# A change to a kernel

A Trainium2 kernel in raw Bass. Each change is traced through the code before it is run; then its result is given, and at the end why.

## The inputs

From the reference program:

~~~python
kernel_name = 'mk_adj_resnorm_d4_adj_r2_6e0825'
~~~

The reference program's inputs, by name, type and shape:

~~~text
x: float32 [8, 1024, 64]
adj: float32 [1024, 1024]
L0_gnn_H: float32 [1024, 64]
L0_gnn_W: float32 [64, 64]
L0_gnn_W_ind: float32 [64, 64]
L0_gnn_a_node: float32 [64]
L0_gnn_a_gn: float32 [64]
L0_gnn_a_ge: float32 [64]
L0_gnn_fcW: float32 [64, 128]
L0_gnn_fcb: float32 [128]
L0_gnn_av: float32 [128]
L1_gnn_Wh: float32 [8, 64, 128]
L1_gnn_bh: float32 [8, 128]
L1_gnn_W_out: float32 [1024, 64]
L1_gnn_b_out: float32 [64]
L2_gnn_intervention_value: float32 [1, 64]
L2_gnn_W1: float32 [64, 128]
L2_gnn_b1: float32 [64]
L2_gnn_W2: float32 [64, 64]
L2_gnn_b2: float32 [64]
L3_gnn_W: float32 [64, 64]
L3_gnn_a: float32 [128]
~~~

## The kernel

This version passes the check below. Parts that the changes do not touch are left out, as marked.

~~~python
from contextlib import ExitStack
import numpy as np
import concourse.bass as bass
from concourse import mybir
F32 = mybir.dt.float32
F16 = mybir.dt.float16
BF16 = mybir.dt.bfloat16
I32 = mybir.dt.int32
ACT = mybir.ActivationFunctionType
ALU = mybir.AluOpType
AX = mybir.AxisListType
P = 128
B, N, D = 8, 1024, 64
NT = N // P
HEADS, HID = 8, 128
E = 64
HALF = 512
NEG = -1.0e30
LOWEST = -3.0e38
SPLIT = 4096.0
# ... lines 21 to 23 left out
FREE = 1
# ... lines 25 to 27 left out
    def sb(self, name, shape, dt=F32):
        return self.ctx.enter_context(self.nc.sbuf_tensor(self.tag + name, shape, dt))
    def ps(self, name, shape, dt=F32):
        return self.ctx.enter_context(self.nc.psum_tensor(self.tag + name, shape, dt))
    def sem(self, name):
        if not self.sems:
            self.ctx.callback(self.clear)
        self.sems.append(self.nc.alloc_semaphore(self.tag + name))
        return self.sems[-1]
# ... lines 37 to 39 left out
def cols(i, width=P):
    return slice(i * width, (i + 1) * width)
def apart(eng, c):
    eng.sem_inc(c["passed"], 1)
# ... lines 44 to 63 left out
            def _(sp):
                for dst, src in pairs:
                    sp.dma_start(dst, src).then_inc(loaded, 16)
                sp.wait_ge(loaded, 16 * len(pairs))
def layer_norm(nc, X, tag, pairs=(), out=None):
# ... lines 69 to 77 left out
        S = {k: m.sem("ln_" + k + tag) for k in ("sum", "mean", "centred", "centred_pool", "squared", "square_sum",
                                                 "var", "std", "rstd", "done", "done_pool", "stored")}
# ... lines 80 to 170 left out
        ones = m.sb("ones0", [P, P])
# ... lines 172 to 193 left out
        def each_lane(eng, steps, ahead=()):
# ... lines 195 to 209 left out
        S = {k: m.sem("l0_" + k) for k in (
            "projected", "projected_n", "projected_c", "projected_g", "ht_copied", "slope", "lrelu", "h_copied", "masked", "nmax", "alpha_exp", "alpha_inv", "alpha", "alphaT_ps",
            "alphaT", "agg_ps", "agg", "agg_exp", "agg_relu", "he", "edge_ps", "q", "Tse", "beta_t", "beta32",
            "beta_hi", "beta", "se_ps", "c_lg", "c_max", "c_sub", "c_exp", "c_sum", "c_inv", "c_ready",
            "cT_ps", "batch")}
# ... lines 215 to 465 left out
                    dve.tensor_scalar(out=st["neg"][:, t, :], in0=adj[:, t % 2, :], scalar1=0.0, scalar2=NEG,
                                      op0=ALU.is_equal, op1=ALU.mult).then_inc(deg_part, 1)
# ... lines 468 to 504 left out
def l0_edges(nc, st, gT, y):
    J = E // 2
    RING = 4
# ... lines 508 to 517 left out
        psA = m.ps("psA", [D, N])
        sel = m.sem("sel_step")
        c_loaded = [m.sem(f"edge_c_loaded{k}") for k in range(RING)]
        S = {k: m.sem("edge_" + k) for k in ("beta", "v", "relu", "exp", "elu", "y", "summed", "g")}
# ... lines 522 to 678 left out
        S = {k: m.sem("comb_" + k) for k in ("ind", "g", "tr", "indT", "fc1", "fc2", "tanh1", "tanh2", "t", "diff", "w", "w1",
                                             "gN", "d", "d2", "d3", "x")}
# ... lines 681 to 688 left out
            def _(sp):
                sp.dma_start(X[:, :, :, :], w["x"]).then_inc(x_loaded, 16)
# ... lines 691 to 772 left out
def layer0(nc, w, c, X):
    with ExitStack() as ctx:
# ... lines 775 to 787 left out
        st["crows"] = nc.dram_tensor("coef_rows", [B * E, N], F32).ap()
# ... lines 789 to 802 left out
        S = {k: m.sem("l1p_" + k) for k in ("x_hi", "x_lo", "m_ps", "m_abs", "m_max", "pow2", "inv", "scale", "ms",
                                            "m_hi", "m_lo", "mask", "xt_ps", "xt_act", "xt_dve")}
# ... lines 805 to 825 left out
                dve.tensor_copy(tab[:, :, BIAS], bh[:, :]).then_inc(S["scale"], 1)
# ... lines 827 to 847 left out
            def _(pool):
                pool.memset(st["H2"][:, :, :, :], 0.0).then_inc(S["mask"], 1)
                pool.wait_ge(S["m_abs"], 2)
                pool.partition_all_reduce(top[:, 1, :], top[:, 0, :], P, bass.bass_isa.ReduceOp.max)\
                    .then_inc(S["m_max"], 1)
# ... lines 853 to 867 left out
            def _(act):
                act.wait_ge(S["m_ps"], 1)
                act.activation(Ms[:, :, :], psM[:, :, :], ACT.Abs).then_inc(S["m_abs"], 1)
                for b in range(B):
                    act.wait_ge(S["xt_ps"], b + 1)
                    act.activation(st["XT1"][D:P, b, :], psX[b % 2][0:D, :], ACT.Copy).then_inc(S["xt_act"], 1)
                    act.activation(st["XT1"][0:D, b, :], psX[b % 2][0:D, :], ACT.Copy).then_inc(S["xt_act"], 1)
def l1_heads(nc, c, st):
    U = B * HEADS
    RING = 4
    with ExitStack() as ctx:
        m = Mem(nc, ctx)
        XT1, XT2, XP, M12, H2, tab = (st[k] for k in ("XT1", "XT2", "XP", "M12", "H2", "tab"))
        neg = c["neg"]
# ... lines 882 to 885 left out
        Z = m.sb("Z1", [P, RING, N])
        Hn = m.sb("Hn1", [P, RING, N], F16)
        Ln = m.sb("Ln1", [P, RING, N], F16)
        mx = m.sb("mx1", [P, RING])
        nb = m.sb("nb1", [P, RING])
        rs = [m.sb(f"rs{q}", [P, NT]) for q in range(2)]
        rinv = m.sb("rinv", [P, 4])
# ... lines 893 to 896 left out
        OT = m.sb("OT", [P, HALF])
        yb = m.sb("yb", [P, HALF])
        yr = m.sb("yr", [P, HALF])
        psS = [m.ps(f"psS{i}", [P, N]) for i in range(2)]
        psA = m.ps("psAtt", [P, HALF])
# ... lines 902 to 905 left out
        S = {k: m.sem("l1_" + k) for k in (
            "scales", "weights", "g_ps", "g_hi", "g_lo", "gt_ps", "gt", "scores", "masked", "bias", "exps", "hi", "lo",
            "o_ps", "rinv32", "rinv_hi", "rinv", "r_ps", "r_copied", "o_scaled", "y_ps", "y_biased", "y", "h2_ps", "h2")}
# ... lines 909 to 914 left out
        def phases(eng, unit):
            unit(0, 0, first=True)
            unit(1, 1, second=True)
            with eng.Fori(1, U // 2 - 1) as i:
                unit(2 * i, 0)
                unit(2 * i + 1, 1)
            unit(U - 2, 0)
            unit(U - 1, 1, last=True)
        with nc.Block() as block:
# ... lines 924 to 937 left out
                def unit(u, q, first=False, second=False, last=False):
                    for t in range(NT):
                        turn(u, t, first)
# ... lines 941 to 958 left out
                def unit(u, q, first=False, second=False, last=False):
                    for t in range(NT):
                        low(u, t, first)
                        if t == 2 and not last:
                            stage_scales(u + 1, 1 - q, first)
                        if t == 3:
                            stage_weights(u, q, first or second)
# ... lines 966 to 993 left out
                def attend(u, half, j0):
                    b, _ = bh(u)
                    for j in range(j0, j0 + 4):
                        pe.matmul(psA[:, :], XP[:, j, b, :], EH[half][:, j, :], start=(j == 0), stop=False)
                        last = pe.matmul(psA[:, :], XP[:, j, b, :], EL[half][:, j, :], start=False, stop=(j == NT - 1))
                    if j0:
                        last.then_inc(S["o_ps"], 1)
# ... lines 1001 to 1070 left out
            def _(act):
                def exps(u, q, t):
                    r = t % RING
                    act.wait_ge(S["bias"], NT * u + t + 1)
                    act.activation(Z[:, r, :], Z[:, r, :], ACT.Exp, bias=nb[:, r:r + 1], scale=TS[q][:, 0:1],
                                   accum_out=rs[q][:, t:t + 1]).then_inc(S["exps"], 1)
# ... lines 1077 to 1083 left out
                def g_high(u):
                    act.wait_ge(S["g_ps"], u + 1)
                    act.activation(gg[:, :, 0:D], psG[:, :].rearrange("p (t f) -> p t f", f=D), ACT.Copy,
                                   scale=1.0 / SPLIT).then_inc(S["g_hi"], 1)
# ... lines 1088 to 1100 left out
                def unit(u, q, first=False, second=False, last=False):
                    for t in range(NT):
                        new = ahead(u, q, t, last)
                        if new:
                            exps(*new)
                            high(new[0], new[2], first and t < 2)
                        if t == 1 and not last:
                            g_high(u + 1)
                        behind(u, q, t, first, second)
# ... lines 1110 to 1117 left out
            def _(dve):
                def mask(u, q, t, early=False):
# ... lines 1120 to 1124 left out
                    dve.tensor_tensor_reduce(out=Z[:, r, :], in0=psS[t % 2][:, :], in1=neg[:, t, :], scale=1.0,
                                             scalar=LOWEST, op0=ALU.add, op1=ALU.max,
                                             accum_out=mx[:, r:r + 1]).then_inc(S["masked"], 1)
                def bias(u, q, t):
                    r = t % RING
                    if t == 0:
                        dve.wait_ge(S["scales"], u + 1)
                    dve.wait_ge(S["masked"], NT * u + t + 1)
                    dve.tensor_scalar(out=nb[:, r:r + 1], in0=mx[:, r:r + 1], scalar1=TS[q][:, 1:2], scalar2=LN_PEAK,
                                      op0=ALU.mult, op1=ALU.add).then_inc(S["bias"], 1)
# ... lines 1135 to 1159 left out
                def scale(i, early=False):
# ... lines 1161 to 1194 left out
                def unit(u, q, first=False, second=False, last=False):
                    for t in range(NT):
                        new = ahead(u, q, t, last)
# ... lines 1198 to 1218 left out
def l1_output(nc, c, X, H2, bout):
    with ExitStack() as ctx:
        m = Mem(nc, ctx, "out_")
        neg, ident = c["neg"], c["ident"]
        Z = m.sb("Z", [P, 4, N])
# ... lines 1224 to 1230 left out
            def _(act):
                h = H2[:, :, :, :].rearrange("p (k t) b f -> p k (t b f)", k=4)
                for k in range(4):
                    act.activation(Z[:, k, :], h[:, k, :], ACT.Abs).then_inc(absd, 1)
            @block.gpsimd
            def _(pool):
                pool.wait_ge(part_max, 5)
                pool.partition_all_reduce(top[:, 1:2], top[:, 0:1], P, bass.bass_isa.ReduceOp.max).then_inc(all_max, 1)
# ... lines 1239 to 1268 left out
        mx = m.sb("mx", [P, 4])
        nb = m.sb("nb", [P, 4])
        rs = [m.sb(f"rs{q}", [P, NT]) for q in range(2)]
        rinv = m.sb("rinv", [P, 4])
        EH = [m.sb(f"EH{k}", [P, NT, HALF], F16) for k in range(2)]
        EL = [m.sb(f"EL{k}", [P, NT, HALF], F16) for k in range(2)]
        OT = m.sb("OT", [P, HALF])
        o1, o2, o3 = (m.sb(k, [P, 4, D]) for k in ("o1", "o2", "o3"))
        psS = [m.ps(f"psS{i}", [P, N]) for i in range(2)]
        psE = [m.ps(f"psE{i}", [P, HALF]) for i in range(2)]
        psA = m.ps("psA", [P, HALF])
        psB = m.ps("psB", [P, HALF])
        psB16 = psB[:, :].bitcast(F16)
        S = {k: m.sem(k) for k in (
            "h_hi", "h_lo", "xt_ps", "xt", "xg", "scores", "masked", "bias", "exps", "transposed", "hi", "lo",
            "o_ps", "ot", "on_ps", "rinv", "o1", "o2", "o3", "x")}
        def phases(eng, unit):
            unit(0, 0, first=True)
            with eng.Fori(0, B // 2 - 1) as i:
                unit(2 * i + 1, 1)
                unit(2 * i + 2, 0)
            unit(B - 1, 1, last=True)
        with nc.Block() as block:
# ... lines 1292 to 1297 left out
                def unit(b, q, first=False, last=False):
                    if not first:
                        add_x(2 * b - 2, b - 1, 0)
                        add_x(2 * b - 1, b - 1, 1)
# ... lines 1302 to 1306 left out
            def _(pe):
                def turn(b, q):
                    pe.wait_ge(S["h_lo"], b + 1)
                    for t in range(NT):
                        last = pe.transpose(psB16[:, cols(t)], HP[q][:, t, :], c["ident16"][:, :])
                    last.then_inc(S["xt_ps"], 1)
# ... lines 1313 to 1318 left out
                def attend(q, half, j0):
                    for j in range(j0, j0 + 4):
                        pe.matmul(psA[:, :], HP[q][:, j, :], EH[half][:, j, :], start=(j == 0), stop=False)
                        last = pe.matmul(psA[:, :], HP[q][:, j, :], EL[half][:, j, :], start=False, stop=(j == NT - 1))
                    if j0:
                        last.then_inc(S["o_ps"], 1)
# ... lines 1325 to 1329 left out
                def unit(b, q, first=False, last=False):
                    for t in range(NT):
# ... lines 1332 to 1341 left out
                        for k in range(2):
                            if not (first and t == 0):
                                pe.wait_ge(S["lo"], 2 * g - 1 + k)
                            for j in range(4):
                                end = pe.transpose(psE[k][:, cols(j)], Z[:, t % 4, cols(4 * k + j)], ident[:, :])
# ... lines 1347 to 1386 left out
            def _(act):
# ... lines 1388 to 1390 left out
                def exps(b, q, t):
                    act.wait_ge(S["bias"], NT * b + t + 1)
                    act.activation(Z[:, t % 4, :], Z[:, t % 4, :], ACT.Exp, bias=nb[:, t % 4:t % 4 + 1],
                                   scale=sc[:, 2:3], accum_out=rs[q][:, t:t + 1]).then_inc(S["exps"], 1)
# ... lines 1395 to 1426 left out
            def _(dve):
# ... lines 1428 to 1440 left out
                def mask(b, q, t):
                    g = NT * b + t
                    dve.wait_ge(S["scores"], g + 1)
                    apart(dve, c)
                    dve.tensor_tensor_reduce(out=Z[:, t % 4, :], in0=psS[t % 2][:, :], in1=neg[:, t, :], scale=1.0,
                                             scalar=LOWEST, op0=ALU.add, op1=ALU.max,
                                             accum_out=mx[:, t % 4:t % 4 + 1]).then_inc(S["masked"], 1)
                def bias(b, t):
                    dve.wait_ge(S["masked"], NT * b + t + 1)
                    dve.tensor_scalar(out=nb[:, t % 4:t % 4 + 1], in0=mx[:, t % 4:t % 4 + 1], scalar1=sc[:, 3:4],
                                      scalar2=LN_PEAK, op0=ALU.mult, op1=ALU.add).then_inc(S["bias"], 1)
                def low(b, t, between=None):
                    g = NT * b + t
                    half = t // 4
                    for k in range(2):
# ... lines 1456 to 1458 left out
                        dve.tensor_tensor(out=EL[half][:, 4 * k:4 * k + 4, cols(t % 4)],
                                          in0=psE[k][:, :].rearrange("p (j n) -> p j n", n=P),
                                          in1=EH[half][:, 4 * k:4 * k + 4, cols(t % 4)],
                                          op=ALU.subtract).then_inc(S["lo"], 1)
                def normalise(i, q, half):
                    dve.wait_ge(S["exps"], 4 * i + 4)
                    dve.reciprocal(rinv[:, :], rs[q][:, 4 * half:4 * half + 4]).then_inc(S["rinv"], 1)
                    dve.wait_ge(S["rinv"], i + 1)
                    dve.wait_ge(S["on_ps"], i + 1)
                    dve.tensor_tensor(out=o1[:, :, :], in0=psB[:, 0:4 * D].rearrange("p (t f) -> p t f", f=D),
                                      in1=rinv[:, :].unsqueeze(2).broadcast_to([P, 4, D]), op=ALU.mult)\
                        .then_inc(S["o1"], 1)
                def finish(i):
                    dve.wait_ge(S["o1"], i + 1)
                    dve.tensor_tensor(out=o2[:, :, :], in0=o1[:, :, :],
                                      in1=bout[:, :].unsqueeze(1).broadcast_to([P, 4, D]), op=ALU.add)\
                        .then_inc(S["o2"], 1)
                    dve.wait_ge(S["o2"], i + 1)
                    dve.wait_ge(S["x"], i + FREE)
                    apart(dve, c)
                    dve.scalar_tensor_tensor(out=o3[:, :, :], in0=o2[:, :, :], scalar=0.01, in1=o2[:, :, :],
                                             op0=ALU.mult, op1=ALU.max).then_inc(S["o3"], 1)
                def unit(b, q, first=False, last=False):
                    for t in range(NT):
                        new = (b, q, t + 2) if t < NT - 2 else None if last else (b + 1, 1 - q, t - NT + 2)
# ... lines 1484 to 1541 left out
def layer2(nc, w, c, X):
    STEPS, PAIRS = 3, B // 2
    with ExitStack() as ctx:
# ... lines 1545 to 1552 left out
        psE, psH, psT, psN = (m.ps(k, [P, N]) for k in ("psE2", "psH2", "psT2", "psN2"))
        zeroed, copied, started = m.sem("l2_zeroed"), m.sem("l2_copied"), m.sem("l2_started")
        S = {k: m.sem("l2_" + k) for k in ("vt0_ps", "vt0", "eff_ps", "eff", "h_ps", "h", "v_ps", "vt", "v")}
        with nc.Block() as block:
            @block.gpsimd
            def _(pool):
                for n, k in enumerate((W1a, W1b, W2)):
                    pool.memset(k[0:D, D:P], 0.0).then_inc(zeroed, 1)
                    pool.wait_ge(zeroed, 2 * n + 1)
                    pool.memset(k[D:P, 0:D], 0.0).then_inc(zeroed, 1)
                    pool.wait_ge(zeroed, 2 * n + 2)
            @block.vector
            def _(dve):
                dve.sem_inc(S["v"], FREE)
                for p in range(PAIRS):
                    pair = slice(2 * p, 2 * p + 2)
                    dve.tensor_copy(V[:, :, pair, :], X[:, :, pair, :]).then_inc(copied, 1)
                    dve.wait_ge(copied, p + 1)
                    dve.tensor_copy(V[0:1, 0, pair, :], o["iv"][:, pair, :]).then_inc(started, 1)
                for p in range(PAIRS):
                    dve.wait_ge(S["vt0_ps"], p + 1)
                    dve.tensor_copy(VT[:, p, :], (psE, psH, psT, psN)[p][:, :]).then_inc(S["vt0"], 1)
                with dve.Fori(0, STEPS) as s:
                    for p in range(PAIRS):
                        i = PAIRS * s + p
                        dve.wait_ge(S["v_ps"], i + 1 + FREE)
                        dve.tensor_scalar(out=VT[:, p, :], in0=psT[:, :], scalar1=b2[:, 0:1], scalar2=None, op0=ALU.add)\
                            .then_inc(S["vt"], 1)
                        dve.tensor_tensor(out=V[:, :, 2 * p:2 * p + 2, :].rearrange("p t b f -> p t (b f)"),
                                          in0=psN[:, :].rearrange("p (t c) -> p t c", c=P),
                                          in1=b2r[:, :, :].rearrange("p b f -> p (b f)").unsqueeze(1)
                                          .broadcast_to([P, NT, P]), op=ALU.add).then_inc(S["v"], 1)
                dve.wait_ge(S["v"], STEPS * PAIRS + FREE)
                dve.tensor_tensor(out=X[:, :, :, :].rearrange("p t b f -> p (t b f)"),
                                  in0=X[:, :, :, :].rearrange("p t b f -> p (t b f)"),
                                  in1=V[:, :, :, :].rearrange("p t b f -> p (t b f)"), op=ALU.add).then_inc(copied, 1)
            @block.tensor
            def _(pe):
                pe.sem_inc(S["v_ps"], FREE)
                for p in range(PAIRS):
                    pe.wait_ge(started, p + 1)
                    for t in range(NT):
                        last = pe.transpose((psE, psH, psT, psN)[p][:, cols(t)],
                                            V[:, t, 2 * p:2 * p + 2, :].rearrange("p b f -> p (b f)"), c["ident"][:, :])
# ... lines 1597 to 1599 left out
                def effects(s, p):
                    i = PAIRS * s + p
                    pe.wait_ge(S["eff"], i + FREE)
                    for j in range(NT):
                        for hf in range(2):
                            last = pe.matmul(psE[:, cols(hf, HALF)],
# ... lines 1606 to 1608 left out
                def update(s, p):
                    i = PAIRS * s + p
                    pe.wait_ge(S["eff"], i + 1 + FREE)
# ... lines 1612 to 1615 left out
                def output(s, p):
                    i = PAIRS * s + p
                    pe.wait_ge(S["h"], i + 1)
                    pe.wait_ge(S["v"], i + FREE)
                    for hf in range(2):
                        pe.matmul(psT[:, cols(hf, HALF)], W2[:, :], HT[:, cols(hf, HALF)], start=True, stop=True)
                    for t in range(NT):
                        last = pe.matmul(psN[:, cols(t)], HT[:, cols(t)], W2[:, :], start=True, stop=True)
                    last.then_inc(S["v_ps"], 1)
                with pe.Fori(0, STEPS) as s:
                    pe.wait_ge(S["v"], PAIRS * s + FREE)
                    effects(s, 0)
                    for p in range(PAIRS):
                        update(s, p)
                        if p + 1 < PAIRS:
                            effects(s, p + 1)
                        output(s, p)
            @block.scalar
            def _(act):
                act.sem_inc(S["eff"], FREE)
                with act.Fori(0, STEPS) as s:
                    for p in range(PAIRS):
                        i = PAIRS * s + p
                        act.wait_ge(S["eff_ps"], i + 1)
                        act.activation(EF[:, :], psE[:, :], ACT.Copy).then_inc(S["eff"], 1)
                        act.wait_ge(S["h_ps"], i + 1)
# ... lines 1642 to 1911 stand in the diff
    return o, [(o[k][:, :], w[k]) for k in o]
def layer3(nc, w, c, X):
    with ExitStack() as ctx:
        m = Mem(nc, ctx)
        W3T, W3, a3 = (w["l3"][k] for k in ("W3T", "W3", "a3"))
        a3b = m.sb("a3b", [D, 2, P])
        A = [m.sb(f"A{k}", [D, P]) for k in range(2)]
        with ExitStack() as inner:
            mi = Mem(nc, inner)
            psA = mi.ps("psA3", [D, 2, P])
            ones, rep, a_ps, done = (mi.sem("l3_" + k) for k in ("ones", "rep", "a_ps", "a"))
            with nc.Block() as block:
                @block.vector
                def _(dve):
                    dve.memset(a3b[:, :, :], 1.0).then_inc(ones, 1)
                    dve.wait_ge(ones, 1)
                    for k in range(2):
                        dve.tensor_scalar(out=a3b[:, k, :], in0=a3b[:, k, :], scalar1=a3[:, k:k + 1], scalar2=None,
                                          op0=ALU.mult).then_inc(rep, 1)
                    dve.wait_ge(a_ps, 1)
                    for k in range(2):
                        dve.tensor_copy(A[k][:, :], psA[:, k, :]).then_inc(done, 1)
                @block.tensor
                def _(pe):
                    pe.wait_ge(rep, 2)
                    for k in range(2):
                        last = pe.matmul(psA[:, k, :], W3[:, :], a3b[:, k, :], start=True, stop=True)
                    last.then_inc(a_ps, 1)
        l3_attention(nc, c, X, W3T, A)
LAYERS = {0: layer0, 1: layer1, 2: layer2, 3: layer3}
WEIGHTS = {1: layer1_weights, 2: layer2_weights, 3: layer3_weights}
def build(nc, w, out, layers=(0, 1, 2, 3)):
    with ExitStack() as ctx:
        m = Mem(nc, ctx)
        X = m.sb("X", [P, NT, B, D])
        c = {"ident": m.sb("ident", [P, P]), "ident16": m.sb("ident16", [P, P], F16),
             "built": m.sem("ident_built"), "passed": m.sem("passed"),
             "neg": m.sb("neg", [P, NT, N], BF16)}
        make_constants(nc, c)
        w = dict(w)
        with ExitStack() as first:
            LAYERS[layers[0]](nc, w, c, X)
        for last, n in zip(layers, layers[1:]):
            with ExitStack() as own:
                w[f"l{n}"], pairs = WEIGHTS[n](Mem(nc, own), w)
                layer_norm(nc, X, f"_{last}", pairs)
                LAYERS[n](nc, w, c, X)
        layer_norm(nc, X, f"_{layers[-1]}", out=out)
def host_layout(v):
    x, adj, H = v["x"], v["adj"], v["L0_gnn_H"]
    tiles = lambda a: a.reshape(NT, P, *a.shape[1:])
    return {
# ... lines 1964 to 1980 left out
        "W3": v["L3_gnn_W"], "W3T": v["L3_gnn_W"].T, "a3": v["L3_gnn_a"].reshape(2, D).T,
# ... lines 1982 to 1996 left out
~~~

## The check

Each version is built for the chip and then run in the instruction-level simulator with its race detector on. The run must end, and the outputs must be finite and agree with the reference within bounds. A version can fail by a data race, a semaphore race, a deadlock, NaN or inf, wrong values, a read of memory that it has not written, or a refusal by the build. The simulator fills memory that was never written with NaN and refuses most reads of bytes that still belong to an earlier tile. The race detector takes semaphore waits and drains, with what follows from them, as order. Queue order serves between TensorE's matmuls and transposes, except in the row-tile case below; on another engine it does not order a compute instruction's write after an earlier compute instruction's read, whatever the distance. It also counts as data races, when nothing orders them, two engines on one PSUM bank and 32-partition quadrant, reads included; two matmuls from different row tiles of one tiling mode into one bank and quadrant; and two Pool instructions in which different Q7 cores both read or both write the same 16 partitions, the cores being counted from each operand's start partition. A wait on an engine's compute instruction covers its earlier compute instructions. Most reads of SBUF or PSUM bytes last written under another tensor's name are refused, padding included.

## Change 1, to the kernel above

~~~diff
--- before.py
+++ after.py
@@ -1642,270 +1642,330 @@
                         act.wait_ge(S["v_ps"], i + FREE)
                         act.activation(HT[:, :], psH[:, :], ACT.Relu, bias=b1[:, 0:1]).then_inc(S["h"], 1)
 def l3_attention(nc, c, X, W3T, A):
-    AHEAD = 3
+    AHEAD = 5
+    SLOPE = 0.2
+    R = D + 1
     with ExitStack() as ctx:
         m = Mem(nc, ctx, "add_")
         neg, ident = c["neg"], c["ident"]
         Xb = [m.sb(f"Xb{q}", [P, NT, D]) for q in range(2)]
         Tb = [m.sb(f"Tb{q}", [D, N]) for q in range(2)]
-        Hb = [m.sb(f"Hb{q}", [P, NT, D]) for q in range(2)]
-        Z = m.sb("Z2", [P, 4, N])
-        Z1 = m.sb("Z1s", [P, 2, N])
-        Z2 = m.sb("Z2s", [P, 2, N])
-        mx = m.sb("mx2", [P, 4])
+        Hb = [m.sb(f"Hb{q}", [P, NT, R]) for q in range(2)]
+        Z = m.sb("Z2", [P, NT, N])
+        up = m.sb("up2", [P, 2, N])
+        mx = m.sb("mx2", [P, NT])
         na = m.sb("na2", [P, 4])
-        nm = m.sb("nm2", [P, 4])
-        nb = m.sb("nb2", [P, 4, 2])
-        rs = [m.sb(f"rs2{q}", [P, NT]) for q in range(2)]
-        ri = m.sb("ri2", [P, NT])
-        e1 = [m.sb(f"e1{q}", [P, NT, 2]) for q in range(2)]
-        ET = m.sb("ET", [P, 2, NT, P])
+        nb = m.sb("nb2", [P, NT])
+        ri = m.sb("ri2", [P, 4])
+        e1 = [m.sb(f"e1{q}", [P, NT]) for q in range(2)]
+        ET = [m.sb(f"ET{h}", [P, NT, HALF]) for h in range(2)]
+        OT = m.sb("OT2", [R, HALF])
         o = m.sb("o2", [P, NT, D])
         oe = m.sb("o2e", [P, NT, D])
         o2 = m.sb("o2b", [P, NT, D])
         psS = [m.ps(f"psT{i}", [P, N]) for i in range(2)]
         psE = [m.ps(f"psU{i}", [P, HALF]) for i in range(2)]
-        psO = m.ps("psO", [P, NT, D])
+        psA = m.ps("psO", [R, HALF])
         psV = m.ps("psV", [P, HALF])
+        psN = psV[:, 0:4 * R].rearrange("p (t r) -> p t r", r=R)
         S = {k: m.sem("at_" + k) for k in (
-            "staged", "t_ps", "t", "v_ps", "v", "e1_ps", "e1", "e2_ps", "masked", "na", "nm", "bias", "exps",
-            "joined", "transposed", "ev0", "ev1", "o_ps", "rinv", "o1", "o2", "oexp", "o3", "x")}
+            "ones", "staged", "t_ps", "t", "v_ps", "v", "e1_ps", "e1", "e2_ps", "masked", "na", "bias", "relu",
+            "joined", "exps", "transposed", "ev0", "ev1", "o_ps", "ot", "on_ps", "rinv", "o1", "o2", "oexp", "o3")}
         def phases(eng, unit):
             unit(0, 0, first=True)
-            with eng.Fori(0, B // 2 - 1) as i:
+            with eng.Fori(0, B // 2 - 2) as i:
                 unit(2 * i + 1, 1)
                 unit(2 * i + 2, 0)
-            unit(B - 1, 1, last=True)
+            unit(B - 3, 1)
+            unit(B - 2, 0, ending=True)
+            unit(B - 1, 1, ending=True, last=True)
+        def later(b, q, t, ahead, last=False):
+            t = t + ahead
+            return (b, q, t) if t < NT else None if last else (b + 1, 1 - q, t - NT)
         with nc.Block() as block:
+            @block.sync
+            def _(sp):
+                def stage(b, q):
+                    sp.dma_start(Xb[q][:, :, :], X[:, :, bass.ds(b, 1), :].squeeze(2)).then_inc(S["staged"], 16)
+                def unit(b, q, first=False, ending=False, last=False):
+                    if not ending:
+                        sp.wait_ge(S["t_ps"], 2 * b + 2)
+                        apart(sp, c)
+                        stage(b + 2, q)
+                stage(0, 0)
+                stage(1, 1)
+                phases(sp, unit)
             @block.gpsimd
             def _(pool):
-                def stage(b, q):
-                    pool.tensor_copy(Xb[q][:, :, :], X[:, :, b, :]).then_inc(S["staged"], 1)
+                def join(b, q, t):
+                    g = NT * b + t
+                    pool.wait_ge(S["relu"], g + 1)
+                    pool.tensor_tensor(out=Z[:, t, :], in0=Z[:, t, :], in1=up[:, t % 2, :], op=ALU.add)\
+                        .then_inc(S["joined"], 1)
                 def add_x(b):
                     pool.wait_ge(S["o3"], b + 1)
-                    pool.tensor_tensor(out=X[:, :, b, :], in0=X[:, :, b, :], in1=o2[:, :, :], op=ALU.add)\
-                        .then_inc(S["x"], 1)
-                def unit(b, q, first=False, last=False):
-                    if not first:
-                        pool.wait_ge(S["t_ps"], 2 * b)
-                    if not last:
-                        stage(b + 1, 1 - q)
+                    pool.tensor_tensor(out=X[:, :, b, :], in0=X[:, :, b, :], in1=o2[:, :, :], op=ALU.add)
+                def unit(b, q, first=False, ending=False, last=False):
+                    for t in range(NT):
+                        tile = later(b, q, t, 2, last)
+                        if tile:
+                            join(*tile)
                     if not first:
                         add_x(b - 1)
-                pool.sem_inc(S["x"], FREE)
-                stage(0, 0)
+                for q in range(2):
+                    pool.memset(Hb[q][:, :, D:R], 1.0).then_inc(S["ones"], 1)
+                join(0, 0, 0)
+                join(0, 0, 1)
                 phases(pool, unit)
                 add_x(B - 1)
             @block.tensor
             def _(pe):
-                def prepare_x(b, q, half, first=False):
+                def prepare_x(b, q, half):
                     if half == 0:
-                        pe.wait_ge(S["staged"], b + 1)
-                    if not first or half:
-                        if half == 0:
-                            pe.wait_ge(S["e1"], 2 * b)
-                        else:
-                            pe.wait_ge(S["t"], 2 * b + half)
-                        apart(pe, c)
+                        pe.wait_ge(S["staged"], 16 * (b + 1))
+                    else:
+                        pe.wait_ge(S["t"], 2 * b + 1)
+                    apart(pe, c)
                     for t in range(4):
                         last = pe.transpose(psV[0:D, cols(t)], Xb[q][:, 4 * half + t, :], ident[:, :])
                     last.then_inc(S["t_ps"], 1)
-                def prepare_v(b, q):
+                def prepare_e(b, q):
                     pe.wait_ge(S["t"], 2 * b + 2)
-                    for t in range(NT):
-                        last = pe.matmul(psV[:, cols(t, D)], Tb[q][:, cols(t)], W3T[:, :], start=True, stop=True)
-                    last.then_inc(S["v_ps"], 1)
-                def prepare_e(b, q, early=False):
-                    if not early:
-                        pe.wait_ge(S["masked"], NT * (b - 1))
                     for hf in range(2):
                         last = pe.matmul(psS[q][:, cols(hf, HALF)], A[1][:, :], Tb[q][:, cols(hf, HALF)],
                                          start=True, stop=True)
                     last.then_inc(S["e2_ps"], 1)
-                    pe.wait_ge(S["v"], b + 1)
                     for t in range(NT):
                         last = pe.matmul(psV[:, t:t + 1], Tb[q][:, cols(t)], A[0][:, 0:1], start=True, stop=True)
                     last.then_inc(S["e1_ps"], 1)
-                def attend(b, q, t, early=False):
+                def prepare_v(b, q):
+                    for t in range(NT):
+                        last = pe.matmul(psV[:, cols(t, D)], Tb[q][:, cols(t)], W3T[:, :], start=True, stop=True)
+                    last.then_inc(S["v_ps"], 1)
+                def transpose(b, t, first=False):
                     g = NT * b + t
-                    pe.wait_ge(S["ev0"], g + 1)
-                    pe.wait_ge(S["ev1"], g + 1)
-                    if t == 0 and not early:
-                        pe.wait_ge(S["o1"], b)
-                    for j in range(NT):
-                        last = pe.matmul(psO[:, t, :], ET[:, t % 2, j, :], Hb[q][:, j, :],
-                                         start=(j == 0), stop=(j == NT - 1))
-                    last.then_inc(S["o_ps"], 1)
-                def unit(b, q, first=False, last=False):
-                    for t in range(NT):
-                        g = NT * b + t
+                    pe.wait_ge(S["exps"], g + 1)
+                    for k in range(2):
+                        if not (first and t == 0):
+                            pe.wait_ge(S[f"ev{k}"], g)
+                        for j in range(4):
+                            end = pe.transpose(psE[k][:, cols(j)], Z[:, t, cols(4 * k + j)], ident[:, :])
+                        end.then_inc(S["transposed"], 1)
+                def attend(b, q, half, quarter, early=False):
+                    if quarter == 0:
+                        if half:
+                            for k in range(2):
+                                pe.wait_ge(S[f"ev{k}"], NT * (b + 1))
+                        else:
+                            for k in range(2):
+                                pe.wait_ge(S[f"ev{k}"], NT * b + 4)
+                        if not early:
+                            pe.wait_ge(S["ot"], 2 * b + half)
+                    for j in (2 * quarter, 2 * quarter + 1):
+                        last = pe.matmul(psA[:, :], Hb[q][:, j, :], ET[half][:, j, :], start=(j == 0), stop=(j == NT - 1))
+                    if quarter == 3:
+                        last.then_inc(S["o_ps"], 1)
+                def turn(i):
+                    pe.wait_ge(S["ot"], i + 1)
+                    for t in range(4):
+                        last = pe.transpose(psN[:, t, :], OT[:, cols(t)], ident[0:R, 0:R])
+                    last.then_inc(S["on_ps"], 1)
+                def unit(b, q, first=False, ending=False, last=False):
+                    for t in range(NT):
+                        transpose(b, t, first)
+                        if t >= 4:
+                            attend(b, q, 0, t - 4, first)
+                        elif not first:
+                            attend(b - 1, 1 - q, 1, t)
                         if t == 0 and not first:
-                            attend(b - 1, 1 - q, NT - 1)
-                        pe.wait_ge(S["joined"], g + 1)
-                        for k in range(2):
-                            if not (first and t == 0):
-                                pe.wait_ge(S[f"ev{k}"], g)
-                            for j in range(4):
-                                end = pe.transpose(psE[k][:, cols(j)], Z[:, t % 4, cols(4 * k + j)], ident[:, :])
-                            end.then_inc(S["transposed"], 1)
-                        if t:
-                            attend(b, q, t - 1, first)
-                        if not last:
-                            if t in (1, 2):
-                                prepare_x(b + 1, 1 - q, t - 1)
+                            pe.wait_ge(S["o1"], 2 * b - 2)
+                            turn(2 * b - 2)
+                        if not ending:
+                            if t == 1:
+                                if not first:
+                                    pe.wait_ge(S["o1"], 2 * b - 1)
+                                else:
+                                    pe.wait_ge(S["v"], 1)
+                                prepare_x(b + 2, q, 0)
+                            if t == 2:
+                                prepare_x(b + 2, q, 1)
                             if t == 3:
-                                prepare_v(b + 1, 1 - q)
-                            if t == 4:
-                                prepare_e(b + 1, 1 - q, first)
-                prepare_x(0, 0, 0, True)
-                prepare_x(0, 0, 1, True)
+                                pe.wait_ge(S["masked"], NT * (b + 1))
+                                prepare_e(b + 2, q)
+                        if t == 4 and not last:
+                            if not ending:
+                                pe.wait_ge(S["e1"], b + 3)
+                            else:
+                                pe.wait_ge(S["o1"], 2 * b - 1)
+                            prepare_v(b + 1, 1 - q)
+                        if t == 5 and not first:
+                            if not last:
+                                pe.wait_ge(S["v"], b + 2)
+                            else:
+                                pe.wait_ge(S["o1"], 2 * b - 1)
+                            turn(2 * b - 1)
+                prepare_x(0, 0, 0)
+                prepare_x(0, 0, 1)
+                prepare_e(0, 0)
+                pe.wait_ge(S["e1"], 1)
+                prepare_x(1, 1, 0)
+                prepare_x(1, 1, 1)
+                prepare_e(1, 1)
+                pe.wait_ge(S["e1"], 2)
                 prepare_v(0, 0)
-                prepare_e(0, 0, True)
                 phases(pe, unit)
-                attend(B - 1, 1, NT - 1)
+                for t in range(4):
+                    attend(B - 1, 1, 1, t)
+                pe.wait_ge(S["o1"], 2 * B - 2)
+                turn(2 * B - 2)
+                pe.wait_ge(S["o1"], 2 * B - 1)
+                turn(2 * B - 1)
             @block.scalar
             def _(act):
-                def copy_t(b, q, half):
-                    act.wait_ge(S["t_ps"], 2 * b + half + 1)
-                    act.activation(Tb[q][:, cols(half, HALF)], psV[0:D, :], ACT.Copy).then_inc(S["t"], 1)
-                def copy_v(b, q):
+                def copy_v(b, q, early=False):
                     act.wait_ge(S["v_ps"], b + 1)
-                    act.activation(Hb[q][:, :, :], psV[:, :].rearrange("p (t f) -> p t f", f=D), ACT.Copy)\
+                    if not early:
+                        act.wait_ge(S["o_ps"], 2 * b - 2)
+                        apart(act, c)
+                    act.activation(Hb[q][:, :, 0:D], psV[:, :].rearrange("p (t f) -> p t f", f=D), ACT.Copy)\
                         .then_inc(S["v"], 1)
-                def exps(b, q, t, early=False):
+                def rise(b, q, t, early=False):
                     g = NT * b + t
-                    r = t % 4
-                    act.wait_ge(S["bias"], g + 1)
+                    act.wait_ge(S["masked"], g + 1)
                     if not early:
                         act.wait_ge(S["joined"], g - 1)
-                        apart(act, c)
-                    act.activation(Z1[:, t % 2, :], Z[:, r, :], ACT.Exp, bias=nb[:, r, 0:1])
-                    act.activation(Z2[:, t % 2, :], Z[:, r, :], ACT.Exp, bias=nb[:, r, 1:2], scale=0.2)\
-                        .then_inc(S["exps"], 1)
+                    act.activation(up[:, t % 2, :], Z[:, t, :], ACT.Relu, bias=e1[q][:, t:t + 1],
+                                   scale=(1.0 - SLOPE) / SLOPE).then_inc(S["relu"], 1)
+                def exps(b, q, t):
+                    act.wait_ge(S["bias"], 2 * b + t // 4 + 1)
+                    act.wait_ge(S["joined"], NT * b + t + 1)
+                    act.activation(Z[:, t, :], Z[:, t, :], ACT.Exp, bias=nb[:, t:t + 1]).then_inc(S["exps"], 1)
                 def exp_o(b):
-                    act.wait_ge(S["o1"], b + 1)
+                    act.wait_ge(S["o1"], 2 * b + 2)
                     act.activation(oe[:, :, :], o[:, :, :], ACT.Exp).then_inc(S["oexp"], 1)
-                def unit(b, q, first=False, last=False):
-                    for t in range(NT):
-                        g = NT * b + t
-                        ahead = t + AHEAD - 1
-                        if ahead < NT:
-                            exps(b, q, ahead)
-                        elif not last:
-                            exps(b + 1, 1 - q, ahead - NT)
-                        act.wait_ge(S["transposed"], 2 * g + 1)
-                        if not (first and t < 2):
-                            act.wait_ge(S["o_ps"], g - 1)
-                        act.activation(ET[:, t % 2, 0:4, :], psE[0][:, :].rearrange("p (j n) -> p j n", n=P), ACT.Copy)\
-                            .then_inc(S["ev0"], 1)
-                        if t in (1, 2) and not last:
-                            copy_t(b + 1, 1 - q, t - 1)
-                        if t == 3 and not last:
-                            copy_v(b + 1, 1 - q)
-                        if t == 1 and not first:
+                def evict(b, t, early=False):
+                    g, half = NT * b + t, t // 4
+                    act.wait_ge(S["transposed"], 2 * g + 1)
+                    if t % 4 == 0 and not early:
+                        act.wait_ge(S["o_ps"], 2 * b + half - 1)
+                    act.activation(ET[half][:, 0:4, cols(t % 4)], psE[0][:, :].rearrange("p (j n) -> p j n", n=P), ACT.Copy)\
+                        .then_inc(S["ev0"], 1)
+                def unit(b, q, first=False, ending=False, last=False):
+                    for t in range(NT):
+                        rising, tile = later(b, q, t, 3, last), later(b, q, t, 1, last)
+                        if tile:
+                            exps(*tile)
+                        if rising:
+                            rise(*rising)
+                        evict(b, t, first)
+                        if t == 4 and not last:
+                            copy_v(b + 1, 1 - q, first)
+                        if t == 6 and not first:
                             exp_o(b - 1)
-                copy_t(0, 0, 0)
-                copy_t(0, 0, 1)
-                copy_v(0, 0)
-                for t in range(AHEAD - 1):
-                    exps(0, 0, t, early=True)
+                act.wait_ge(S["ones"], 2)
+                copy_v(0, 0, True)
+                for t in range(2):
+                    rise(0, 0, t, early=True)
+                rise(0, 0, 2)
+                exps(0, 0, 0)
                 phases(act, unit)
                 exp_o(B - 1)
             @block.vector
             def _(dve):
+                def copy_t(b, q, half):
+                    dve.wait_ge(S["t_ps"], 2 * b + half + 1)
+                    dve.tensor_copy(Tb[q][:, cols(half, HALF)], psV[0:D, :]).then_inc(S["t"], 1)
+                def copy_o(i, early=False):
+                    dve.wait_ge(S["o_ps"], i + 1)
+                    if not early:
+                        dve.wait_ge(S["on_ps"], i)
+                    dve.tensor_copy(OT[:, :], psA[:, :]).then_inc(S["ot"], 1)
                 def copy_e1(b, q):
                     dve.wait_ge(S["e1_ps"], b + 1)
-                    dve.tensor_copy(e1[q][:, :, 0], psV[:, 0:NT]).then_inc(S["e1"], 1)
-                    dve.tensor_scalar(out=e1[q][:, :, 1], in0=psV[:, 0:NT], scalar1=0.2, scalar2=None, op0=ALU.mult)\
+                    dve.tensor_scalar(out=e1[q][:, :], in0=psV[:, 0:NT], scalar1=1.0 - SLOPE, scalar2=None, op0=ALU.mult)\
                         .then_inc(S["e1"], 1)
-                def mask(b, q, t):
+                def mask(b, q, t, early=False):
                     g = NT * b + t
-                    r = slice(t % 4, t % 4 + 1)
                     if t == 0:
                         dve.wait_ge(S["e2_ps"], b + 1)
+                    if not early:
+                        dve.wait_ge(S["transposed"], 2 * g - 14)
                     apart(dve, c)
-                    dve.tensor_tensor_reduce(out=Z[:, t % 4, :], in0=psS[q][:, :],
-                                             in1=neg[:, t, :], scale=1.0, scalar=LOWEST, op0=ALU.add, op1=ALU.max,
-                                             accum_out=mx[:, r]).then_inc(S["masked"], 1)
-                def bias_1(b, q, t):
-                    g = NT * b + t
-                    r = slice(t % 4, t % 4 + 1)
-                    dve.wait_ge(S["masked"], g + 1)
-                    if t == 0:
-                        dve.wait_ge(S["e1"], 2 * b + 2)
-                        apart(dve, c)
-                    dve.tensor_scalar(out=na[:, r], in0=mx[:, r], scalar1=e1[q][:, t, 0:1], scalar2=-1.0,
-                                      op0=ALU.add, op1=ALU.mult).then_inc(S["na"], 1)
-                def bias_2(b, q, t):
-                    r = slice(t % 4, t % 4 + 1)
-                    dve.wait_ge(S["na"], NT * b + t + 1)
-                    dve.scalar_tensor_tensor(out=nm[:, r], in0=na[:, r], scalar=0.2, in1=na[:, r],
-                                             op0=ALU.mult, op1=ALU.min).then_inc(S["nm"], 1)
-                def bias_3(b, q, t):
-                    dve.wait_ge(S["nm"], NT * b + t + 1)
-                    dve.tensor_scalar(out=nb[:, t % 4, :], in0=e1[q][:, t, :], scalar1=nm[:, t % 4:t % 4 + 1],
-                                      scalar2=None, op0=ALU.add).then_inc(S["bias"], 1)
-                def join(b, q, t):
-                    g = NT * b + t
-                    dve.wait_ge(S["exps"], g + 1)
-                    dve.scalar_tensor_tensor(out=Z[:, t % 4, :], in0=Z1[:, t % 2, :], scalar=1.0, in1=Z2[:, t % 2, :],
-                                             op0=ALU.mult, op1=ALU.max,
-                                             accum_out=rs[q][:, t:t + 1]).then_inc(S["joined"], 1)
-                def normalise(b, q):
-                    dve.wait_ge(S["joined"], NT * b + NT)
-                    dve.reciprocal(ri[:, :], rs[q][:, :]).then_inc(S["rinv"], 1)
-                    dve.wait_ge(S["rinv"], b + 1)
-                    dve.wait_ge(S["o_ps"], NT * b + NT)
-                    dve.tensor_tensor(out=o[:, :, :], in0=psO[:, :, :],
-                                      in1=ri[:, :].unsqueeze(2).broadcast_to([P, NT, D]), op=ALU.mult)\
+                    dve.tensor_tensor_reduce(out=Z[:, t, :], in0=psS[q][:, :],
+                                             in1=neg[:, t, :], scale=SLOPE, scalar=LOWEST, op0=ALU.add, op1=ALU.max,
+                                             accum_out=mx[:, t:t + 1]).then_inc(S["masked"], 1)
+                def bias(b, q, half, early=False):
+                    i, r = 2 * b + half, slice(4 * half, 4 * half + 4)
+                    dve.wait_ge(S["masked"], 4 * i + 4)
+                    dve.wait_ge(S["e1"], b + 1)
+                    if not early:
+                        dve.wait_ge(S["bias"], i)
+                    apart(dve, c)
+                    dve.scalar_tensor_tensor(out=na[:, :], in0=mx[:, r], scalar=-(1.0 - SLOPE) / SLOPE, in1=e1[q][:, r],
+                                             op0=ALU.mult, op1=ALU.subtract).then_inc(S["na"], 1)
+                    dve.wait_ge(S["na"], i + 1)
+                    dve.scalar_tensor_tensor(out=nb[:, r], in0=na[:, :], scalar=0.0, in1=mx[:, r],
+                                             op0=ALU.min, op1=ALU.subtract).then_inc(S["bias"], 1)
+                def evict(b, t, early=False):
+                    g, half = NT * b + t, t // 4
+                    dve.wait_ge(S["transposed"], 2 * g + 2)
+                    if t % 4 == 0 and not early:
+                        dve.wait_ge(S["o_ps"], 2 * b + half - 1)
+                    dve.tensor_copy(ET[half][:, 4:8, cols(t % 4)], psE[1][:, :].rearrange("p (j n) -> p j n", n=P))\
+                        .then_inc(S["ev1"], 1)
+                def normalise(i, half):
+                    dve.wait_ge(S["on_ps"], i + 1)
+                    dve.reciprocal(ri[:, :], psN[:, :, D]).then_inc(S["rinv"], 1)
+                    dve.wait_ge(S["rinv"], i + 1)
+                    dve.tensor_tensor(out=o[:, 4 * half:4 * half + 4, :], in0=psN[:, :, 0:D],
+                                      in1=ri[:, :].unsqueeze(2).broadcast_to([P, 4, D]), op=ALU.mult)\
                         .then_inc(S["o1"], 1)
                 def finish(b):
                     dve.wait_ge(S["oexp"], b + 1)
                     dve.tensor_scalar(out=oe[:, :, :], in0=oe[:, :, :], scalar1=1.0, scalar2=-1.0, op0=ALU.min,
                                       op1=ALU.add).then_inc(S["o2"], 1)
                     dve.wait_ge(S["o2"], b + 1)
-                    dve.wait_ge(S["x"], b + FREE)
                     apart(dve, c)
                     dve.scalar_tensor_tensor(out=o2[:, :, :], in0=o[:, :, :], scalar=0.0, in1=oe[:, :, :],
                                              op0=ALU.max, op1=ALU.add).then_inc(S["o3"], 1)
-                def later(b, q, t, ahead, last=False):
-                    t = t + ahead
-                    return (b, q, t) if t < NT else None if last else (b + 1, 1 - q, t - NT)
-                def unit(b, q, first=False, last=False):
-                    for t in range(NT):
-                        g = NT * b + t
-                        new, before, joining = (later(b, q, t, k, last) for k in (AHEAD, AHEAD - 1, 1))
-                        if new:
-                            mask(*new)
-                        if before:
-                            bias_3(*before)
-                        if joining:
-                            join(*joining)
-                        if t == NT - AHEAD and not last:
-                            copy_e1(b + 1, 1 - q)
-                        if new:
-                            bias_1(*new)
+                def unit(b, q, first=False, ending=False, last=False):
+                    for t in range(NT):
                         if t == 0 and not first:
-                            normalise(b - 1, 1 - q)
-                        dve.wait_ge(S["transposed"], 2 * g + 2)
-                        if not (first and t < 2):
-                            dve.wait_ge(S["o_ps"], g - 1)
-                        dve.tensor_copy(ET[:, t % 2, 4:8, :], psE[1][:, :].rearrange("p (j n) -> p j n", n=P))\
-                            .then_inc(S["ev1"], 1)
-                        if new:
-                            bias_2(*new)
-                        if t == 2 and not first:
+                            copy_o(2 * b - 2)
+                        if t == 1 and not first:
+                            normalise(2 * b - 2, 0)
+                        if t == 4:
+                            if not first:
+                                copy_o(2 * b - 1)
+                            if not ending:
+                                copy_e1(b + 2, q)
+                        tile = later(b, q, t, AHEAD, last)
+                        if tile:
+                            mask(*tile, early=first and t < 3)
+                            if t in (2, 6):
+                                bias(tile[0], tile[1], tile[2] // 4)
+                        evict(b, t, first)
+                        if t in (1, 2) and not ending:
+                            copy_t(b + 2, q, t - 1)
+                        if t == 5 and not first:
+                            normalise(2 * b - 1, 1)
+                        if t == 7 and not first:
                             finish(b - 1)
+                copy_t(0, 0, 0)
+                copy_t(0, 0, 1)
                 copy_e1(0, 0)
+                copy_t(1, 1, 0)
+                copy_t(1, 1, 1)
+                copy_e1(1, 1)
                 for t in range(AHEAD):
-                    mask(0, 0, t)
-                    bias_1(0, 0, t)
-                    bias_2(0, 0, t)
-                    if t < AHEAD - 1:
-                        bias_3(0, 0, t)
-                join(0, 0, 0)
+                    mask(0, 0, t, early=True)
+                    if t == 3:
+                        bias(0, 0, 0, early=True)
                 phases(dve, unit)
-                normalise(B - 1, 1)
+                copy_o(2 * B - 2)
+                normalise(2 * B - 2, 0)
+                copy_o(2 * B - 1)
+                normalise(2 * B - 1, 1)
                 finish(B - 1)
 def layer3_weights(m, w):
     o = {"W3T": m.sb("W3T", [D, D]), "W3": m.sb("W3", [D, D]), "a3": m.sb("a3", [D, 2])}
~~~

### Trace

1. Hunks in order, all in `l3_attention`:
 - Constants and buffers: `AHEAD` 5, `SLOPE`, `R`=65; `Hb` gains a ones column; `Z` and `mx` get 8 slots; new `up`, `OT`; `ET` split by half; `Z1`, `Z2`, `nm`, `rs` go. PSUM: `psS` 2x2 banks, `psE` 2, `psA` 1, `psV` 1, with `psN` a view of `psV`.
 - Semaphores: `x`, `nm` go; `ones`, `relu`, `ot`, `on_ps` come.
 - `phases`: unit 0, loop i=0..1 (units 1 to 4), then 5, 6 (ending), 7 (ending, last).
 - Sync: a DMA stages `Xb`. Pool: `join`, and `add_x` without an increment.
 - PE: preparation two batches ahead, `attend` by halves, `turn`.
 - Act: `rise`, `exps`, `evict`, `copy_v`. DVE: `copy_t`, `copy_o`, `copy_e1`, `mask`, batched `bias`, `normalise`, `finish`.

2. Space. Per partition: `Z` 32 KiB, `ET` 32, `up` 8, `Tb` 8, `Xb` 4, `Hb` about 4, the three `o` tensors 6, `OT` 2: about 96 KiB. `X` adds 16 and `neg` 16. Far below the usable 208 KiB. PSUM is 4+2+1+1 = 8 banks, which fits exactly. `psN` is 4*65=260 fp32, inside one bank. Each `attend` output is 512 fp32, one bank.

3. Operands. `dve.reciprocal(ri, psN[:, :, D])` and the multiply take one PSUM tensor each. `scalar_tensor_tensor` in `bias` uses SBUF only. Pool's `join` touches SBUF `Z` and `up` only. The mask formula gives 0.2*(e2+neg); `Relu(4*Z + 0.8*e1)` plus Z gives the leaky value up to a row constant 0.2*e1, which softmax drops. For the bias: `na` = -4*mx - 0.8*e1; `min(na,0) - mx` is minus the row maximum. The arithmetic holds.

4. `Z` reuse. `mask` of tile g waits `transposed >= 2*g - 14`, that is 2*(g-8)+2, both transposes of the tile that held the slot. Tile 8 waits 2; it is issued in unit 0 at t=3, while PE's tile 0 needs only earlier masks. `first and t < 3` exempts tiles 5, 6, 7 alone, which have fresh slots. The slot reuse is ordered.

5. `up` reuse. `rise` g waits `joined >= g - 1`, covering tile g-2, the last reader of `up[t % 2]`. `exps` waits `joined >= g + 1` before writing `Z` in place, after `rise` read it. Ordered.

6. `psV` has many users. In unit b: `turn(2b-2)` at t=0; `prepare_x` at t=1 after `o1 >= 2b-1`; its second half after `t`; `prepare_e` after `t >= 2b'+2`; `prepare_v` after `e1 >= b+3`; `turn(2b-1)` after `v >= b+2`; the next t=0 after `o1`. At b=1, t=0 the wait is `o1 >= 0`, so is `copy_v(1)` finished? `transpose(1, 0)` waits `ev0 >= 8`, and Act's `evict(0, 7)` follows `copy_v` at t=4. Ordered by that line.

7. `e1[q]`. Its new reader is Act: `rise` passes `bias=e1[q][:, t:t + 1]`. Its writer is `copy_e1(b + 2, q)`, same q, in DVE's unit b at t=4. Has every rise of batch b been ordered before this write? Take b=0. `rise(0,0,5)` is issued by Act at t=2, `rise(0,0,6)` at t=3, `rise(0,0,7)` at t=4 (three ahead).
 DVE's write to `e1[0]` waits `e1_ps >= 3`. PE raises that in `prepare_e(2, 0)` at its t=3, after `transpose(0, 3)`, which waits `exps >= 4` and `ev0 >= 3`. `exps` 4 is Act's `exps(0,0,3)` at t=2; `ev0` 3 is `evict(0, 2)` at t=2. These cover Act up to `rise(0,0,5)` and no further. `prepare_e` also waits `masked >= 8` and `t`, both raised by DVE.

8. Other DVE waits before that write: `evict(0, 3)` waits `transposed >= 8`, raised by PE's tile 3, with the same Act history. The t=3 mask of tile 8 waits `transposed >= 2`. The DVE never waits on `relu` or `joined`. So `rise(0,0,6)` and `rise(0,0,7)`, reading columns 6 and 7, have no order against `copy_e1(2, 0)`, which writes all eight columns. It is a write-after-read race across Act and DVE. The engines are unsynchronised except through semaphores, as the Trainium skill's architecture page states.

9. Does it recur? In a middle unit b=3, PE's tile (3,3) again carries only Act's t=2 work, and `copy_o(2b-1)` waits `o_ps >= 2b`, raised by `attend(b-1, .., 1, 3)` at PE t=3 behind the same transposes. Units 0 to 5 all have it; 6 and 7 skip `copy_e1` as `ending`. `apart(dve, c)` only increments `passed` and adds no wait.

10. `o2` without `x`. `finish(b)` writes `o2` in unit b+1 at t=7; `add_x(b-1)` read it at the end of Pool's unit b. DVE's `evict(b+1, 7)` rests on `transposed`, which rests on `exps` and `joined` of tile (b+1,7), a Pool instruction after `add_x(b-1)`. That closes the loop's trips.
 The tail differs. Pool's unit 7 joins tiles 2 to 7, then issues `add_x(6)`, then `add_x(7)`; no later Pool increment exists. DVE's last `finish(7)` waits `oexp >= 8` and its own `o2` only; these trace to `o1`, PE and Act, never to `add_x(6)`. So Pool's read of `o2` for batch 6 and the DVE's write for batch 7 are unordered: a second race.

11. Remaining places. `Xb[q]` is refilled after `t_ps >= 2*b + 2`, PE's finished reads of batch b. `X` batch b+2 is read by DMA while `add_x` writes batches below b: disjoint. `nb` halves are rewritten after the mask's `transposed` wait covers their exps. `Hb`'s ones columns reach PE through `ones`, Act and `v`. No cycle of waits appears.

12. Weighing. Space and operand rules show nothing refused. The first fault is the unordered `copy_e1` write of `e1[0]` against Act's `rise` of tiles 6 and 7 in unit 0. It is missing from the wait graph on every schedule; `o2` at the tail repeats the class. Overwritten columns could also alter values, but the unordered pair is met first. The forecast is a data race.

Verdict before the run: it fails with a data race (chance of passing: 4 in 100).

### Result

The version failed with a semaphore race.

~~~text
SemaphoreRace: PE (I-9187) waits for semaphore $103 add_at_staged >= 16, which can be met by SP (I-8956) (incremented it to 16) and also by SP (I-8957) (incremented it to 32): on hardware the wait may pass after either.
~~~

## Trying a fix

The message says PE's wait for `add_at_staged` >= 16 (I-9187) can be met by SP's I-8956, which takes it to 16, or by I-8957, which takes it to 32. Change 1 made `stage` a DMA and issues `stage(0, 0)` and `stage(1, 1)` back to back on one semaphore. Nothing orders batch 1's increments after batch 0's or after PE's wait, so the count does not show which buffer landed. Later pairs share it too.

A repair needs one semaphore per `Xb` slot, counted per pair of batches: `8 * (b - q) + 16`. The slot's next DMA already waits for `t_ps`, behind PE's wait.

The races of steps 7 and 10 are also real: `copy_e1` needs `relu`, and `finish` needs the removed `x`.

~~~diff
--- before.py
+++ after.py
@@ -1670,6 +1670,6 @@
         psN = psV[:, 0:4 * R].rearrange("p (t r) -> p t r", r=R)
         S = {k: m.sem("at_" + k) for k in (
-            "ones", "staged", "t_ps", "t", "v_ps", "v", "e1_ps", "e1", "e2_ps", "masked", "na", "bias", "relu",
-            "joined", "exps", "transposed", "ev0", "ev1", "o_ps", "ot", "on_ps", "rinv", "o1", "o2", "oexp", "o3")}
+            "ones", "staged0", "staged1", "t_ps", "t", "v_ps", "v", "e1_ps", "e1", "e2_ps", "masked", "na", "bias", "relu",
+            "joined", "exps", "transposed", "ev0", "ev1", "o_ps", "ot", "on_ps", "rinv", "o1", "o2", "oexp", "o3", "x")}
         def phases(eng, unit):
             unit(0, 0, first=True)
@@ -1687,5 +1687,5 @@
             def _(sp):
                 def stage(b, q):
-                    sp.dma_start(Xb[q][:, :, :], X[:, :, bass.ds(b, 1), :].squeeze(2)).then_inc(S["staged"], 16)
+                    sp.dma_start(Xb[q][:, :, :], X[:, :, bass.ds(b, 1), :].squeeze(2)).then_inc(S[f"staged{q}"], 16)
                 def unit(b, q, first=False, ending=False, last=False):
                     if not ending:
@@ -1705,5 +1705,6 @@
                 def add_x(b):
                     pool.wait_ge(S["o3"], b + 1)
-                    pool.tensor_tensor(out=X[:, :, b, :], in0=X[:, :, b, :], in1=o2[:, :, :], op=ALU.add)
+                    pool.tensor_tensor(out=X[:, :, b, :], in0=X[:, :, b, :], in1=o2[:, :, :], op=ALU.add)\
+                        .then_inc(S["x"], 1)
                 def unit(b, q, first=False, ending=False, last=False):
                     for t in range(NT):
@@ -1715,4 +1716,5 @@
                 for q in range(2):
                     pool.memset(Hb[q][:, :, D:R], 1.0).then_inc(S["ones"], 1)
+                pool.sem_inc(S["x"], FREE)
                 join(0, 0, 0)
                 join(0, 0, 1)
@@ -1723,5 +1725,5 @@
                 def prepare_x(b, q, half):
                     if half == 0:
-                        pe.wait_ge(S["staged"], 16 * (b + 1))
+                        pe.wait_ge(S[f"staged{q}"], 8 * (b - q) + 16)
                     else:
                         pe.wait_ge(S["t"], 2 * b + 1)
@@ -1926,4 +1928,5 @@
                                       op1=ALU.add).then_inc(S["o2"], 1)
                     dve.wait_ge(S["o2"], b + 1)
+                    dve.wait_ge(S["x"], b + FREE)
                     apart(dve, c)
                     dve.scalar_tensor_tensor(out=o2[:, :, :], in0=o[:, :, :], scalar=0.0, in1=oe[:, :, :],
@@ -1939,4 +1942,6 @@
                                 copy_o(2 * b - 1)
                             if not ending:
+                                dve.wait_ge(S["relu"], NT * (b + 1))
+                                apart(dve, c)
                                 copy_e1(b + 2, q)
                         tile = later(b, q, t, AHEAD, last)
~~~

Each staging semaphore now has one DMA in flight: batch b + 2's follows PE's transposes of batch b, so a count names one buffer. The `relu` wait rests on Act's t=4 `rise`, which needs only DVE work through t=3, and `x` waits on the previous batch's `add_x`; neither closes a cycle. Two more semaphores are the space cost. The remaining risk is a further unordered pair or a value fault that the first message hid. Chance of passing: 77 in 100.

The patched version passed the check.

The run confirms that one semaphore per `Xb` slot removes the reported race; the patched version was not run on a chip. The patch cures the fault and keeps DMA staging two batches ahead. One semaphore per slot is not the only repair: on one semaphore, SP could also wait for the first DMA's full count before it starts the next, so that the later increments come after those that PE's wait counts. It gives up the removal of `x`, and `copy_e1` now waits for Act. The `relu` and `x` waits were not tested alone, so the run does not prove that either was needed. The printed lines show no further place to mend.

## Why change 1 failed

The Trainium skill's DMA page gives the rule: up to 16 engines finish independently, so two DMAs in flight can fill each other's count, and it asks for one semaphore per in-flight slot. Before the change, Pool's `tensor_copy` staged the batches, one increment each from one engine in order. A chip would be exposed too: PE could transpose `Xb[0]` before all its bytes landed, as the page reports stale partitions in one test.

The trace in hindsight. Step 11 went wrong. It closed `Xb[q]` with "refilled after `t_ps >= 2*b + 2`", which orders the overwrite, and never tested the arrival wait `16 * (b + 1)`.

Steps 7 to 9 hold on the printed lines: `rise(0,0,6)` and `rise(0,0,7)` have no order against `copy_e1(2, 0)`. Step 10's `o2` pair at the tail holds as well. The failing run reported neither, and the patched version orders both, so no run shows them as faults. Step 12 was wrong to take the `copy_e1` pair for the first fault and to forecast a data race: PE's wait comes at the start of the block, before either pair.

To carry over. When staging moves from compute copies to DMAs, check each wait on the DMA semaphore against every DMA that shares it. If a DMA that the wait does not count is ordered neither after the wait nor after the increments that the wait counts, the wait may pass before the counted bytes have landed.
